# A change to a kernel

A Trainium2 kernel in raw Bass for eight cores. Each change is traced through the code before it is run; then its result is given, and at the end why.

## The inputs

From the reference program:

~~~python
kernel_name = 'mk_adaln_d1_jaxref_r4_85a4fd'
_drawn_inputs = setup_inputs
def setup_inputs(seed: int=0):
    np.random.seed(seed)
    _w = jnp.asarray
    def _L0_attn_setup():
        import jax, jax.numpy as jnp
        import numpy as np
        B, SQ, H = (2, 512, 512)
        NH = 16
        HN = H // NH
        key = jax.random.key(seed)
        ks = jax.random.split(key, 6)
        query = jax.random.normal(ks[0], (B, SQ, H), dtype=jnp.float32)
        k_in = jax.random.normal(ks[1], (B, SQ, H), dtype=jnp.float32)
        v_in = jax.random.normal(ks[2], (B, SQ, H), dtype=jnp.float32)
        Wqkv = jax.random.normal(ks[3], (3 * H, H), dtype=jnp.float32) * (1.0 / np.sqrt(H))
        Wproj = jax.random.normal(ks[4], (H, H), dtype=jnp.float32) * (1.0 / np.sqrt(H))
        bproj = jnp.zeros((H,), dtype=jnp.float32)
        return {'query': query, 'key': k_in, 'value': v_in, 'Wqkv': Wqkv, 'Wproj': Wproj, 'bproj': bproj}
    _L0_attn_in = _L0_attn_setup()
    def _L0_ffn_setup():
        import jax, jax.numpy as jnp
        import numpy as np
        DIM = 512
        HID = 1408
        ZERO_POINT = 128.0
        def _qlinear(x, wq, scale):
            W = (wq.astype(jnp.float32) - ZERO_POINT) * scale[:, None]
            return jnp.einsum('bsd,hd->bsh', x, W)
        key = jax.random.key(seed)
        ks = jax.random.split(key, 7)
        B, S = (4, 512)
        sg = jax.random.uniform(ks[1], (HID,)) * (0.02 / np.sqrt(DIM)) + 0.0001
        su = jax.random.uniform(ks[3], (HID,)) * (0.02 / np.sqrt(DIM)) + 0.0001
        sd = jax.random.uniform(ks[5], (DIM,)) * (0.02 / np.sqrt(HID)) + 0.0001
        return {'x': jax.random.normal(ks[0], (B, S, DIM), dtype=jnp.float32), 'wq_gate': jax.random.randint(ks[2], (HID, DIM), 0, 64, dtype=jnp.int32), 's_gate': sg, 'wq_up': jax.random.randint(ks[4], (HID, DIM), 0, 64, dtype=jnp.int32), 's_up': su, 'wq_down': jax.random.randint(ks[6], (DIM, HID), 0, 64, dtype=jnp.int32), 's_down': sd}
    _L0_ffn_in = _L0_ffn_setup()
    _L0_c = _w((lambda *s: np.random.randn(*s).astype(np.float32) * 0.05)(2, 512))
    _L0_wmod = _w((lambda *s: np.random.randn(*s).astype(np.float32) * 0.05)(512, 6 * 512) * 512 ** (-0.5))
    _d = {'L0_attn_query': _L0_attn_in['query'], 'L0_attn_key': _L0_attn_in['key'], 'L0_attn_value': _L0_attn_in['value'], 'L0_attn_Wqkv': _L0_attn_in['Wqkv'], 'L0_attn_Wproj': _L0_attn_in['Wproj'], 'L0_attn_bproj': _L0_attn_in['bproj'], 'L0_ffn_wq_gate': _L0_ffn_in['wq_gate'], 'L0_ffn_s_gate': _L0_ffn_in['s_gate'], 'L0_ffn_wq_up': _L0_ffn_in['wq_up'], 'L0_ffn_s_up': _L0_ffn_in['s_up'], 'L0_ffn_wq_down': _L0_ffn_in['wq_down'], 'L0_ffn_s_down': _L0_ffn_in['s_down'], 'L0_c': _L0_c, 'L0_wmod': _L0_wmod}
    _x0 = _d['L0_attn_query']
    _d['L0_attn_query'] = jax.random.normal(jax.random.fold_in(jax.random.key(seed), 1), (2, 1024, 512), dtype=_x0.dtype)
    del _x0
    return _d
def setup_inputs(seed=0):
    import zlib
    import numpy as np
    out = dict(_drawn_inputs(seed))
    spreads = {'L0_attn_bproj': (0.0, 0.334)}
    factors = {'L0_attn_Wqkv': 3.369,
     'L0_attn_Wproj': 3.366,
     'L0_ffn_s_gate': 8.0,
     'L0_ffn_s_up': 8.0,
     'L0_ffn_s_down': 8.0}
    for name, (base, spread) in spreads.items():
        noise = np.random.default_rng([zlib.crc32(name.encode()), seed]).standard_normal(out[name].shape)
        drawn = base * np.exp(spread * noise) if base else spread * noise
        out[name] = jnp.asarray(drawn.astype(out[name].dtype))
    for name, factor in factors.items():
        out[name] = (out[name] * factor).astype(out[name].dtype)
    return out
~~~

## The kernel

This version passes the check below. Parts that the changes do not touch are left out, as marked.

~~~python
import numpy as np
import concourse.bass as bass
import concourse.mybir as mybir
from concourse.bass_utils import run_bass_kernel_spmd
FP32 = mybir.dt.float32
FP32R = mybir.dt.float32r
INT32 = mybir.dt.int32
ALU = mybir.AluOpType
ACT = mybir.ActivationFunctionType
AX = mybir.AxisListType
CORES = 8
P = 128
B, SEQ, D = 2, 1024, 512
NTOK = B * SEQ
NH, HD = 16, 32
QUARTERS = CORES // B
OWN = SEQ // QUARTERS
OT = OWN // P
KT = D // P
CH_HEADS = NH // B
HG = P // HD
NHG = CH_HEADS // HG
NG = B * NHG
KV = CH_HEADS * HD
HID = 1408
HT = HID // P
BANK = 512
CH = BANK
NCH = NTOK // CH
CT = CH // P
NKT = SEQ // P
NMOD = 6
CA, SA, GA, GB, CB, SB = range(NMOD)
MOD_COLUMNS = (1, 0, 2, 5, 4, 3)
EPS = 1e-5
GATE_FLOOR = 0.25
ZERO_POINT = 128.0
EXACT_R = 2048.0
NORM = float(np.float32(1.0) / np.sqrt(np.float32(HD)))
USES = [("P", 0, CA), ("S", 0, CA), ("P", 0, SA), ("S", 0, SA), ("K", 0, 0), ("K", 0, 1), ("Q", 0, 0), ("V", 0, 0), ("V", 0, 1),
# ... lines 41 to 43 left out
USE_AT = {use: n for n, use in enumerate(USES)}
STAGED = [use for use in USES if use[0] in "KQ"]
K_ROWS, Q_ROWS = (0, 0, 1), (0, 1, 0)
STACK = len(K_ROWS) * HD
ROUNDS = HG * OT * 2
UNITS = NG * NKT
PAIRS = UNITS // 2
PSLOTS = 4
PROJ_AT = {3 * NKT: 0, 3 * NKT + 2: 1}
LOW_ORDER = (2, 0, 3, 1)
CLOCK_STEPS = 6
PIECES = 8
PIECES_IN = {u: 1 for u in range(UNITS - 3 * PIECES, UNITS)}
assert sum(PIECES_IN.values()) == 3 * PIECES
ROUND_ORDER = [(g, h, qt, half) for b in range(B) for half in range(2)
               for g in range(b * NHG, (b + 1) * NHG) for h in range(HG) for qt in range(OT)]
FIRST_ROUND = {ch: ch * NHG * HG * OT for ch in range(NCH)}
LAST_ROUND = {g: max(n for n, r in enumerate(ROUND_ORDER) if r[0] == g) for g in range(NG)}
ROUNDS_IN = {("V", 1, 0): 5, ("P", 1, GA): 1, ("V", 1, 1): 5, ("P", 1, GB): 1, ("K", 2, 0): 2, ("K", 2, 1): 2,
             ("Q", 2, 0): 3, ("V", 2, 0): 5, ("V", 2, 1): 5, ("S", 2, GA): 1, ("S", 2, GB): 1, ("K", 3, 0): 1,
             ("K", 3, 1): 2, ("V", 3, 0): 6, ("P", 3, CB): 1, ("V", 3, 1): 6, ("P", 3, SB): 1}
TURN_X = (("V", 0, 0), ("V", 1, 0), ("K", 2, 1))
SECOND_SPLIT = (("V", 0, 0), ("V", 1, 0), ("Q", 2, 0))
VECTOR_SPLIT = 3
STATS_AT = (None, ("Q", 0, 0), ("K", 1, 1))
NORM_AT = (("K", 0, 1), ("K", 1, 0), ("V", 1, 1))
FIRST_TURN = ("K", 3, 0)
TURN_AT = NKT - 2
WP_HI_AT = (1, 2, 3, 4)
WP_LO_AT = (3, 3, 4, 5)
STEP_ROUNDS = (2, 2, 2, 2, 2, 2, 0, 0) + (2, 2, 0, 0, 0, 0, 0, 0)
assert sum(ROUNDS_IN.values()) + sum(STEP_ROUNDS) == NG * ROUNDS
def build(nc, x, cT, wmod, wq, wk, wv, wproj, bproj, wg, sg, wu, su, wd, sd, out):
    base = (nc.sbuf_base + 31) // 32 * 32
    mark = [base]
    def place(name, shape, dtype, at=None):
        size = 4 * int(np.prod(shape[1:]))
        where = mark[0] if at is None else at
        t = nc.alloc_sbuf_tensor_at(name, shape, dtype, offset=where)
        if at is None:
            mark[0] = where + (size + 31) // 32 * 32
        return t, where
# ... lines 86 to 101 left out
    nmax, _ = place("nmax", [P, 2, HG, OT], FP32)
    wmax, _ = place("wmax", [P, 3, PIECES], FP32)
    wmax1, _ = place("wmax1", [P, 1], FP32)
    wmax_row, _ = place("wmax_row", [1, P], FP32)
    wmax_all, _ = place("wmax_all", [1, 1], FP32)
    wide, _ = place("wide", [1, 1], INT32)
    k_stack, q_stack, at_kst, at_qst = [], [], [], []
    for b in range(B):
        t, at = place(f"k_stack{b}", [P, NHG, HG, SEQ], FP32R)
        k_stack.append(t), at_kst.append(at)
        t, at = place(f"q_stack{b}", [P, NHG, HG, OWN], FP32R)
# ... lines 113 to 126 left out
    q_stage, _ = place("q_stage", [P, 2, CH], FP32R, at=at_wraw + 8 * KT * KV)
    gate_raw, _ = place("gate_raw", [P, 2, D], FP32, at=at_wraw + 8 * KT * KV)
    early_end = mark[0]
    assert early_end <= nc.sbuf_usable_end, (early_end, nc.sbuf_usable_end)
    mark[0] = early
    wp_raw, _ = place("wp_raw", [P, NG, D], FP32)
    wp_lo, _ = place("wp_lo", [P, NG, D], FP32R, at=early)
    wp_hi, _ = place("wp_hi", [P, NG, D], FP32R)
    assert 4 * NG * D <= 4 * CT * D
    ffn_at = []
    for j in range(2):
        ffn_at.append(place(f"ffn_raw{j}", [P, HT * D], INT32)[1])
    ffn_at.append(at_kst[0])
    ctx, _ = place("ctx", [P, OWN], FP32)
    rden, _ = place("rden", [P, OWN], FP32)
    ctx_hi, _ = place("ctx_hi", [P, 2, OWN], FP32R)
    ctx_lo, _ = place("ctx_lo", [P, 2, OWN], FP32R)
    bproj_bc, _ = place("bproj_bc", [P, D], FP32)
    sd_bc, _ = place("sd_bc", [P, D], FP32)
    assert mark[0] <= at_gates
    psum2, _ = place("psum2", [P, 2, HG, OWN], FP32, at=at_wraw)
    assert 2 * HG * OWN <= 2 * KT * KV
    ffn_raw = [place(f"ffn_int{j}", [P, HT * D], INT32, at=ffn_at[j])[0] for j in range(3)]
    ffn_w = [place(f"ffn_w{j}", [P, HT * D], FP32, at=ffn_at[j])[0] for j in range(3)]
    ffn_w_r = [place(f"ffn_w_r{j}", [P, HT * D], FP32R, at=ffn_at[j])[0] for j in range(3)]
    x1, _ = place("x1", [P, OT, D], FP32, at=at_kst[0] + 4 * HT * D)
    assert HT * D + OT * D <= NHG * HG * SEQ
    hs, _ = place("hs", [P, 2, HT, OWN], FP32R, at=at_kst[1])
    xs, _ = place("xs", [P, 2, KT, OWN], FP32R, at=at_kst[1] + 8 * HT * OWN)
    assert 2 * (HT + KT) * OWN <= NHG * HG * SEQ
    gsil, _ = place("gsil", [P, 2, OWN], FP32, at=at_v)
    gated, _ = place("gated", [P, 2, OWN], FP32, at=at_v + 8 * OWN)
    x2full, _ = place("x2full", [P, KT, OWN], FP32, at=at_v + 16 * OWN)
    xn2, _ = place("xn2", [P, OT, D], FP32, at=at_wmod)
    yy, _ = place("yy", [P, OT, D], FP32, at=at_wmod + 4 * OT * D)
    S = nc.alloc_psum_tensor("S", [P, HG, BANK], FP32)
    M = nc.alloc_psum_tensor("M", [P, 2, BANK], FP32)
    A = nc.alloc_psum_tensor("A", [P, 2, BANK], FP32)
    def sem(name):
        return nc.alloc_semaphore(name)
    c_loaded, small_loaded, own_loaded, wp_loaded, rows_loaded, stored = (sem(n) for n in (
        "c_loaded", "small_loaded", "own_loaded", "wp_loaded", "rows_loaded", "stored"))
    k_restacked = [sem(f"k_restacked{ch}") for ch in range(NCH)]
    q_restacked = [sem(f"q_restacked{b}") for b in range(B)]
    x_loaded = [sem(f"x_loaded{i}") for i in range(2)]
    w_loaded = [sem(f"w_loaded{i}") for i in range(3)]
    wmod_loaded = [sem(f"wmod_loaded{i}") for i in range(2)]
    ffn_loaded = [sem(f"ffn_loaded{j}") for j in range(3)]
    consts_ready, selectors_ready, pool_chain, dve_chain, cond_ready = (sem(n) for n in (
        "consts_ready", "selectors_ready", "pool_chain", "dve_chain", "cond_ready"))
    var_ready, rstd_ready, xn_ready, xT_ready = (sem(n) for n in ("var_ready", "rstd_ready", "xn_ready", "xT_ready"))
    hT_hi_ready, hT_full_ready, hT_lo_ready = (sem(n) for n in ("hT_hi_ready", "hT_full_ready", "hT_lo_ready"))
    w_hi_ready, w_lo_ready = ([sem(f"{n}{i}") for i in range(3)] for n in ("w_hi_ready", "w_lo_ready"))
    use_done, part_hi = sem("use_done"), sem("part_hi")
    bank_free = [sem(f"bank_free{i}") for i in range(2)]
    ones_ready, max_ready, max_done, nmax_ready, m_turned, mrow_ready = (sem(n) for n in (
        "ones_ready", "max_ready", "max_done", "nmax_ready", "m_turned", "mrow_ready"))
    scores_ready, exp_done, pair_done, pv_done, den_done = (sem(n) for n in (
        "scores_ready", "exp_done", "pair_done", "pv_done", "den_done"))
    rden_ready, ctx_ready, ctx_hi_ready, ctx_lo_ready = (sem(n) for n in (
        "rden_ready", "ctx_ready", "ctx_hi_ready", "ctx_lo_ready"))
    wp_gated, wp_hi_ready, wp_lo_ready, proj_ready, gates_sized, gates_ready, residual_ready = (sem(n) for n in (
        "wp_gated", "wp_hi_ready", "wp_lo_ready", "proj_ready", "gates_sized", "gates_ready", "residual_ready"))
    conv_ready, wide_conv_ready, rows_scaled = sem("conv_ready"), sem("wide_conv_ready"), sem("rows_scaled")
    wmax_ready, wmax_reduced, wmax_spread, wide_ready = (sem(n) for n in (
        "wmax_ready", "wmax_reduced", "wmax_spread", "wide_ready"))
    x1_ready, var2_ready, rstd2_ready, xn2_ready, x2T_ready, x2_hi, x2_full, x2_lo, x2_hi_late, x2_full_late, x2_lo_late = (sem(n) for n in (
        "x1_ready", "var2_ready", "rstd2_ready", "xn2_ready", "x2T_ready", "x2_hi", "x2_full", "x2_lo", "x2_hi_late", "x2_full_late", "x2_lo_late"))
    gate_done, up_done, silu_done, gated_ready, h_hi, h_lo, h_lo_last, down_done, y_scaled = (sem(n) for n in (
        "gate_done", "up_done", "silu_done", "gated_ready", "h_hi", "h_lo", "h_lo_last", "down_done", "y_scaled"))
    y_ready = [sem(f"y_ready{tt}") for tt in range(OT)]
    def wait(eng, semaphore, value):
        if value > 0:
            eng.wait_ge(semaphore, value)
    KINDS = ("K", "Q", "V")
    COPIED = 16 * len(K_ROWS) * HG
    def staging(use):
        kind, _, i = use
        return q_stage if kind == "Q" else stage[:, i, :, :]
    def restack_keys(eng, ch, rows):
        wait_evacuated(eng, ("K", ch, NHG - 1))
        at = ch % (NCH // B) * CH
        for row in rows:
            for h in range(HG):
                to = k_stack[ch // (NCH // B)][HD * row:HD * (row + 1), :, h, at:at + CH]
                of = stage[HD * h:HD * (h + 1), :, K_ROWS[row], :]
                eng.dma_start(to.bitcast(FP32), of.bitcast(FP32)).then_inc(k_restacked[ch], 16)
    def restack_queries(eng, b, rows):
        wait_evacuated(eng, ("Q", b * (NCH // B), 0))
        for row in rows:
            for h in range(HG):
                to = q_stack[b][HD * row:HD * (row + 1), :, h, :]
                of = q_stage[HD * h:HD * (h + 1), Q_ROWS[row], :].rearrange("d (g t) -> d g t", g=NHG)
                eng.dma_start(to.bitcast(FP32), of.bitcast(FP32)).then_inc(q_restacked[b], 16)
    def rounds_in(use):
        first = sum(ROUNDS_IN.get(u, 0) for u in USES[:USE_AT[use]])
        return range(first, first + ROUNDS_IN.get(use, 0))
    TURNED = rounds_in(FIRST_TURN).stop
    assert LAST_ROUND[0] < TURNED
    def rounds_of(u):
        first = sum(ROUNDS_IN.values()) + sum(STEP_ROUNDS[:u])
        return range(first, first + sum(STEP_ROUNDS[u:u + 1]))
    def sums_to(j):
        return sum(not direct(before) for before in range(j + 1))
    def direct(j):
        return 2 * j % NKT == NKT - 2
    def pieces_of(u):
        first = sum(PIECES_IN.get(before, 0) for before in range(u))
        return range(first, first + PIECES_IN.get(u, 0))
    def uses_of(ch):
        return [use for use in USES if use[1] == ch]
    def wait_evacuated(eng, use):
        n = USE_AT[use]
        eng.wait_ge(bank_free[n % 2], n // 2 + 1)
    def by_width(eng, program, wide_weights, weights):
        eng.wait_ge(wide_ready, 1)
        is_wide = eng.value_load(wide[0:1, 0:1])
        with eng.If(is_wide == 0):
            program(weights)
        with eng.Else():
            program(wide_weights)
    def if_wide(eng, program):
        eng.wait_ge(wide_ready, 1)
        is_wide = eng.value_load(wide[0:1, 0:1])
        with eng.If(is_wide != 0):
            program()
    columns_done, columns_ready = sem("columns_done"), sem("columns_ready")
    def gate_bank(ht):
        return A[:, 0, 0:OWN] if ht == 0 else S[:, ht % 2, 0:OWN]
    def up_bank(ht):
        return A[:, 1, 0:OWN] if ht == 0 else S[:, 2 + ht % 2, 0:OWN]
# ... lines 258 to 260 left out
    def _(sp):
        def load_x(ch):
            wait(sp, xT_ready, (ch - 1) * KT)
            sp.dma_start(xin[:, ch % 2, :, :], x[ch]).then_inc(x_loaded[ch % 2], 16)
        def load_mod(n):
            wait(sp, use_done, USE_AT[next(use for use in USES if use[0] == "P" and use[2] == n - 2)] + 1 if n >= 2 else 0)
            sp.dma_start(wmod_sb[:, n % 2, :, :], wmod[n]).then_inc(wmod_loaded[n % 2], 16)
        def load_w(part):
            sp.dma_start(w_raw[:, part, :, :], (wk, wq, wv)[part]).then_inc(w_loaded[part], 16)
        sp.dma_start(cond_in[:, :, :], cT).then_inc(c_loaded, 16)
        load_x(0)
        load_mod(CA)
# ... lines 273 to 277 left out
        load_mod(GA)
        load_mod(GB)
        load_x(2)
        restack_keys(sp, 0, range(2))
        restack_queries(sp, 0, range(2))
        load_x(3)
        restack_keys(sp, 1, range(2))
        load_mod(CB)
        load_mod(SB)
        restack_keys(sp, 2, range(2))
        restack_queries(sp, 1, range(2))
        sp.wait_ge(xT_ready, 3 * KT)
        sp.dma_start(wp_raw[:, :, :], wproj).then_inc(wp_loaded, 16)
        restack_keys(sp, 3, range(2))
        sp.wait_ge(use_done, len(USES))
        sp.dma_start(ffn_raw[0][:, :], wg).then_inc(ffn_loaded[0], 16)
        sp.dma_start(ffn_raw[1][:, :], wu).then_inc(ffn_loaded[1], 16)
        sp.dma_start(bproj_bc[:, :], bproj.rearrange("(o n) -> o n", o=1).broadcast_to([P, D])).then_inc(rows_loaded, 16)
        sp.dma_start(sd_bc[:, :], sd.rearrange("(o n) -> o n", o=1).broadcast_to([P, D])).then_inc(rows_loaded, 16)
        sp.wait_ge(scores_ready, NHG * NKT)
        sp.dma_start(x1[:, :, :], x[0][:, 0:OT, :]).then_inc(own_loaded, 16)
        sp.dma_start(ffn_raw[2][:, :], wd).then_inc(ffn_loaded[2], 16)
        def reload_weights():
            sp.wait_ge(conv_ready, 3 * PIECES)
            for j, w in enumerate((wg, wu, wd)):
                sp.dma_start(ffn_raw[j][:, :], w).then_inc(ffn_loaded[j], 16)
        if_wide(sp, reload_weights)
        for tt in range(OT):
            sp.wait_ge(y_ready[tt], 1)
            sp.dma_start(out[tt * P:(tt + 1) * P, :], yy[:, tt, :]).then_inc(stored, 16)
        sp.wait_ge(stored, 16 * OT)
    @block.tensor
    def _(pe):
        def mod_partial(n, bank):
            for kt in range(KT):
                rows = slice(HD * kt, HD * (kt + 1))
                mm = pe.matmul(bank[rows, :], cond[:, kt, :], wmod_sb[:, n % 2, kt, :], start=True, stop=True, tile_position=(0, HD * kt))
            return mm
        def mod_sum(n, bank):
            if n in (GA, GB):
                return pe.matmul(bank, own_row[:, :], partial[:, n % 2, :], start=True, stop=True)
            for jt in range(KT):
                mm = pe.matmul(bank[:, jt * B:(jt + 1) * B], partial[:, n % 2, jt * P:(jt + 1) * P], quarter[:, 0:B], start=True, stop=True)
            return mm
        def turn_x(ch, tiles):
            pe.wait_ge(xn_ready, ch + 1)
            for kt in tiles:
                wait(pe, hT_full_ready, (ch - 1) * KT + kt + 1)
                if ch > VECTOR_SPLIT:
                    pe.wait_ge(hT_hi_ready, (ch - 1) * KT + kt + 1)
                for i in range(CT):
                    mm = pe.transpose(S[:, kt, i * P:(i + 1) * P], xin[:, ch % 2, i, kt * P:(kt + 1) * P], ident[:, :])
                mm.then_inc(xT_ready, 1)
        def three(target, left, right, kt, first, last):
            (left_hi, left_lo), (right_hi, right_lo) = left, right
            pe.matmul(target, left_lo, right_hi, start=first, stop=False)
            pe.matmul(target, left_hi, right_lo, start=False, stop=False)
            return pe.matmul(target, left_hi, right_hi, start=False, stop=last)
        def keys_high(n, tiles, rounds):
            _, ch, i = USES[n]
            for kt in tiles:
                pe.wait_ge(hT_hi_ready, ch * KT + kt + 1)
                for w in (w_hi, w_lo):
                    pe.matmul(A[:, n % 2, :], w[:, 0, kt, i * P:(i + 1) * P], hT_hi[:, ch % 2, kt, :], start=(kt == 0 and w is w_hi), stop=False)
                key_rounds(rounds, kt)
        def key_rounds(rounds, step):
            for left in rounds[step * len(rounds) // (2 * KT):(step + 1) * len(rounds) // (2 * KT)]:
                max_scores(left)
        def keys_low(n, rounds):
            _, ch, i = USES[n]
            for kt in range(KT):
                pe.wait_ge(hT_lo_ready, ch * KT + kt + 1)
                mm = pe.matmul(A[:, n % 2, :], w_hi[:, 0, kt, i * P:(i + 1) * P], hT_lo[:, ch % 2, kt, :], start=False, stop=(kt == KT - 1))
                if kt == KT - 1:
                    mm.then_inc(use_done, 1)
                key_rounds(rounds, KT + kt)
# ... lines 354 to 397 left out
        def max_scores(n):
# ... lines 399 to 408 left out
            pe.matmul(M[:, n % 2, :], q_stack[b][0:STACK, hg, h, qt * P:(qt + 1) * P],
                      k_stack[b][0:STACK, hg, h, half * BANK:(half + 1) * BANK], start=True, stop=True).then_inc(max_ready, 1)
        def turn_m(g, rounds):
            pe.wait_ge(nmax_ready, g + 1)
            pe.wait_ge(max_done, rounds)
            wait(pe, mrow_ready, g)
            for r in range(HG * OT):
                h, qt = r // OT, r % OT
                mm = pe.transpose(M[0:1, r // 4, r % 4 * P:(r % 4 + 1) * P], nmax[:, g % 2, h, qt:qt + 1], ident[:, :])
            mm.then_inc(m_turned, 1)
        def scores(u):
            g, kt = u // NKT, u % NKT
            b, hg = g // NHG, g % NHG
            if kt == 0:
                pe.wait_ge(mrow_ready, g + 1)
                pe.wait_ge(ones_ready, g + 1)
            wait(pe, exp_done, u - 1)
            for h in range(HG):
                mm = pe.matmul(S[:, u % 2 * 2 + h // 2, h % 2 * OWN:(h % 2 + 1) * OWN], k_stack[b][0:STACK + 1, hg, h, kt * P:(kt + 1) * P],
                               q_stack[b][0:STACK + 1, hg, h, :], start=True, stop=True)
            mm.then_inc(scores_ready, 1)
        def pv(u):
            g, kt = u // NKT, u % NKT
            b, hg = g // NHG, g % NHG
            pe.wait_ge(exp_done, u + 1)
            if kt == 0:
                wait(pe, ctx_ready, (g - 1) * OT)
            for h in range(HG):
                at = (hg * HG + h) * HD
                mm = pe.matmul(A[HD * h:HD * (h + 1), g % 2, 0:OWN], v[:, b * NKT + kt, at:at + HD], probs[:, u % PSLOTS, h, :],
                               start=(kt == 0), stop=(kt == NKT - 1), tile_position=(0, HD * h), skip_group_check=True)
            mm.then_inc(pv_done, 1)
        def den(j, tiles=range(2)):
# ... lines 442 to 448 left out
            for t, term in enumerate(terms):
                for h in range(HG):
                    mm = pe.matmul(A[HD * h:HD * (h + 1), g % 2, OWN:2 * OWN], ones[:, :], term[:, h, :],
                                   start=False, stop=(last and t == len(terms) - 1), tile_position=(0, HD * h), skip_group_check=True)
            if tiles[-1] == 1:
                mm.then_inc(den_done, 1)
        def proj(g):
            if g == 0:
                pe.wait_ge(wp_lo_ready, NG)
                pe.wait_ge(mrow_ready, NG)
            for tt in range(OT):
                pe.wait_ge(ctx_lo_ready, g * OT + tt + 1)
                tokens = slice(tt * P, (tt + 1) * P)
                three(M[:, tt, :], [c[:, g % 2, tokens] for c in (ctx_hi, ctx_lo)], [w[:, g, :] for w in (wp_hi, wp_lo)],
                      g, g == 0, g == NG - 1).then_inc(proj_ready, 1)
        def keep_clock(steps, bank):
            for _ in range(steps):
                pe.matmul(bank, ident[:, :], ident[:, :], start=True, stop=True)
        pe.wait_ge(consts_ready, 1)
        keep_clock(28, M[:, 0, 0:P])
# ... lines 469 to 522 left out
        for at, n in enumerate((CB, SB)):
# ... lines 524 to 530 left out
        def ffn(weights):
            def typed(a):
                return a if weights is ffn_w_r else a.bitcast(FP32)
            if weights is ffn_w:
                pe.wait_ge(wide_conv_ready, 3)
            gate_w, up_w, down_w = weights
            gate_w, up_w = (w[:, :].rearrange("p (t n) -> p t n", t=KT) for w in (gate_w, up_w))
            down_w = down_w[:, :].rearrange("p (t n) -> p t n", t=HT)
            def gate_up(ht, w, bank):
                for h in range(2):
                    for kt in range(KT):
                        mm = pe.matmul(bank, w[:, kt, ht * P:(ht + 1) * P], typed(xs[:, h, kt, :]),
                                       start=(h + kt == 0), stop=(h * kt == KT - 1))
                return mm
            def down(ht, tt, parts=range(2)):
                for h in parts:
                    if ht < HT - 1:
                        pe.wait_ge((h_hi, h_lo)[h], ht + 1)
                    else:
                        pe.wait_ge((h_hi, h_lo_last)[h], (HT, 1)[h])
                    mm = pe.matmul(M[:, tt, :], typed(hs[:, h, ht, tt * P:(tt + 1) * P]), down_w[:, ht, :],
                                   start=(h + ht == 0), stop=(h * ht == HT - 1))
                return mm
            for h, order in enumerate((range(KT), LOW_ORDER)):
                for n, kt in enumerate(order):
                    if kt < KT // 2:
                        pe.wait_ge((x2_hi, x2_lo)[h], kt + 1)
                    else:
                        pe.wait_ge((x2_hi_late, x2_lo_late)[h], kt + 1 - KT // 2)
                    for w, bank, done in ((gate_w, gate_bank(0), gate_done), (up_w, up_bank(0), up_done)):
                        mm = pe.matmul(bank, w[:, kt, 0:P], typed(xs[:, h, kt, :]), start=(h + n == 0), stop=(h * n == KT - 1))
                        if h * n == KT - 1:
                            mm.then_inc(done, 1)
            pe.wait_ge(x2_full, KT // 2)
            pe.wait_ge(x2_full_late, KT // 2)
            for ht in range(1, HT):
                wait(pe, silu_done, ht - 1)
                gate_up(ht, gate_w, gate_bank(ht)).then_inc(gate_done, 1)
                wait(pe, gated_ready, ht - 1)
                gate_up(ht, up_w, up_bank(ht)).then_inc(up_done, 1)
                if ht == 2:
                    pe.wait_ge(conv_ready, 3 * PIECES)
                    pe.wait_ge(x1_ready, 1)
                if ht >= 2:
                    for tt in range(OT):
                        down(ht - 2, tt)
            for tt in range(OT):
                down(HT - 2, tt)
            for tt in range(OT):
                down(HT - 1, tt, (0,))
            for tt in range(OT):
                down(HT - 1, tt, (1,)).then_inc(down_done, 1)
        pe.wait_ge(conv_ready, 2 * PIECES)
        pe.wait_ge(ctx_ready, NG * OT)
        pe.wait_ge(columns_ready, 2)
        by_width(pe, ffn, ffn_w, ffn_w_r)
    @block.scalar
    def _(act):
        act.dma_start(sg_col[:, :], sg).then_inc(small_loaded, 16)
        act.dma_start(su_col[:, :], su).then_inc(small_loaded, 16)
        act.wait_ge(c_loaded, 16)
        act.wait_ge(consts_ready, 1)
        nc.scalar.activation(cond[:, :, 0:B], cond_in[:, :, :], ACT.Silu).then_inc(cond_ready, 1)
        def high_w(part):
            act.wait_ge(w_loaded[part], 16)
            nc.scalar.activation(w_hi[:, part, :, :], w_raw[:, part, :, :], ACT.Copy).then_inc(w_hi_ready[part], 1)
        def split_x(ch, tiles):
            if ch == 0:
                for n in (CA, SA):
                    wait_evacuated(act, ("S", 0, n))
            wait(act, use_done, USE_AT[("V", ch - 2, 1)] + 1 if ch >= 2 else 0)
            for kt in tiles:
                n = ch * KT + kt
                b = ch // (NCH // B)
                act.wait_ge(xT_ready, n + 1)
                nc.scalar.activation(hT_full[:, ch % 2, kt, :], S[:, kt, :], ACT.Identity, bias=modcol[:, SA, kt, b:b + 1],
                                     scale=modcol[:, CA, kt, b:b + 1]).then_inc(hT_full_ready, 1)
                if ch < VECTOR_SPLIT:
                    continue
                nc.scalar.activation(hT_hi[:, ch % 2, kt, :], S[:, kt, :], ACT.Identity, bias=modcol[:, SA, kt, b:b + 1],
                                     scale=modcol[:, CA, kt, b:b + 1]).then_inc(hT_hi_ready, 1)
        def evacuate(n):
            kind, ch, i = USES[n]
            bank = A[:, n % 2, :]
            if kind == "S" and i not in (GA, GB):
                return
            act.wait_ge(use_done, n + 1)
            if kind == "P":
                wait(act, use_done, next((USE_AT[u] + 1 for u in USES if u[0] == "S" and u[2] == i - 2), 0))
                nc.scalar.activation(partial[:, i % 2, :], bank, ACT.Copy).then_inc(bank_free[n % 2], 1)
            elif kind in "KQ":
                if kind == "K" and ch > 0:
                    act.wait_ge(k_restacked[ch - 1], COPIED)
                if kind == "Q" and ch > 0:
                    act.wait_ge(q_restacked[0], COPIED)
                act.wait_ge(w_lo_ready[2 if kind == "Q" else i], 1)
                nc.scalar.activation(staging(USES[n])[:, 0, :], bank, ACT.Copy, scale=NORM if kind == "Q" else 1.0).then_inc(part_hi, 1)
            elif kind == "V":
                at = ch * CT + 2 * i
                nc.scalar.activation(v[:, at:at + 2, :], bank.rearrange("p (t n) -> p t n", t=2), ACT.Copy).then_inc(bank_free[n % 2], 1)
            else:
                act.wait_ge(q_restacked[1], COPIED)
                nc.scalar.activation(gate_raw[:, i - GA, :], bank, ACT.Copy).then_inc(bank_free[n % 2], 1)
        def copy_m(g):
            act.wait_ge(m_turned, g + 1)
            nc.scalar.activation(q_stack[g // NHG][STACK:STACK + 1, g % NHG, :, :].rearrange("p h t -> p (h t)"),
                                 M[0:1, :, :].rearrange("p h t -> p (h t)"), ACT.Copy).then_inc(mrow_ready, 1)
        def convert_weights(n):
            j, piece = n // PIECES, n % PIECES
            at = slice(piece * HT * D // PIECES, (piece + 1) * HT * D // PIECES)
            act.wait_ge(wmax_ready, n + 1)
            nc.scalar.activation(ffn_w_r[j][:, at], ffn_raw[j][:, at], ACT.Copy, bias=-ZERO_POINT).then_inc(conv_ready, 1)
        def high_ctx(g):
            for half in range(OT):
                at = slice(half * P, (half + 1) * P)
                act.wait_ge(ctx_ready, g * OT + half + 1)
                wait(act, proj_ready, (g - 1) * OT)
                nc.scalar.activation(ctx_hi[:, g % 2, at], ctx[:, at], ACT.Copy).then_inc(ctx_hi_ready, 1)
        for use in uses_of(0)[:4]:
            evacuate(USE_AT[use])
        high_w(0)
        split_x(0, range(KT))
        high_w(1)
        high_w(2)
        for ch in range(NCH):
            for use in uses_of(ch)[4 if ch == 0 else 0:]:
                evacuate(USE_AT[use])
                if ch + 1 < NCH:
                    if use == TURN_X[ch]:
                        split_x(ch + 1, range(2))
                    if use == SECOND_SPLIT[ch]:
                        split_x(ch + 1, range(2, KT))
                if use == FIRST_TURN:
                    copy_m(0)
                behind = USES[USE_AT[use] - 1]
                if behind[0] == "K" and behind[2] == NHG - 1:
                    restack_keys(act, ch, range(2, 3))
                if behind[0] == "Q":
                    restack_queries(act, ch // (NCH // B), range(2, 3))
        for u in range(UNITS):
            g, kt = u // NKT, u % NKT
            act.wait_ge(scores_ready, u + 1)
            wait(act, pv_done, u - PSLOTS + 1)
            if u >= PSLOTS:
                j = (u - PSLOTS) // 2
                if direct(j):
                    act.wait_ge(den_done, j + 1)
                else:
                    act.wait_ge(pair_done, sums_to(j))
            nc.scalar.activation(probs[:, u % PSLOTS, :, :].rearrange("p h t -> p (h t)"),
                                 S[:, u % 2 * 2:u % 2 * 2 + 2, :].rearrange("p h t -> p (h t)"), ACT.Exp).then_inc(exp_done, 1)
            if u in WP_HI_AT:
                part = WP_HI_AT.index(u)
                act.wait_ge(wp_gated, 1)
                nc.scalar.activation(wp_hi[:, part, :], wp_raw[:, part, :], ACT.Copy).then_inc(wp_hi_ready, 1)
            if kt == TURN_AT and g + 1 < NG:
                copy_m(g + 1)
            if kt == 5 and g >= 1:
                high_ctx(g - 1)
            for n in pieces_of(u - 1):
                if n < 2 * PIECES:
                    convert_weights(n)
        high_ctx(NG - 1)
        for n in range(2 * PIECES, 3 * PIECES):
            convert_weights(n)
        act.wait_ge(columns_ready, 2)
        for part, ready in ((xs[:, 0, :, :], x2_hi), (x2full, x2_full)):
            for kt in range(KT // 2):
                act.wait_ge(x2T_ready, KT + kt + 1)
                nc.scalar.activation(part[:, kt, :], S[:, kt, 0:OWN], ACT.Identity,
                                     bias=modcol[:, SB, kt, 0:1], scale=modcol[:, CB, kt, 0:1]).then_inc(ready, 1)
        act.wait_ge(xn2_ready, OT)
        nc.scalar.activation(x1[:, :, :], M[:, :, :], ACT.Copy).then_inc(x1_ready, 1)
        act.wait_ge(small_loaded, 32)
        for ht in range(HT + 1):
            if ht < HT:
                act.wait_ge(gate_done, ht + 1)
                wait(act, gated_ready, ht - 1)
                nc.scalar.activation(gsil[:, ht % 2, :], gate_bank(ht), ACT.Silu, scale=sg_col[:, ht:ht + 1]).then_inc(silu_done, 1)
            if ht >= 1:
                act.wait_ge(gated_ready, ht)
                nc.scalar.activation(hs[:, 0, ht - 1, :], gated[:, (ht - 1) % 2, :], ACT.Copy).then_inc(h_hi, 1)
    @block.vector
    def _(dve):
        links = [0]
        def link(instruction):
            links[0] += 1
            instruction.then_inc(dve_chain, 1)
            dve.wait_ge(dve_chain, links[0])
        def stats_x(ch, tiles=range(CT)):
            dve.wait_ge(x_loaded[ch % 2], 16 * (ch // 2 + 1))
            wait(dve, rstd_ready, ch)
            for i in tiles:
                last = nc.vector.bn_stats(stats[:, i, :], xin[:, ch % 2, i, :])
            if tiles[-1] < CT - 1:
                return
            link(last)
            for i in range(CT):
                last = nc.vector.bn_aggr(meanvar[:, i, :], stats[:, i, :])
            last.then_inc(var_ready, 1)
        def norm_x(ch):
            dve.wait_ge(rstd_ready, ch + 1)
            for i in range(CT):
                last = nc.vector.tensor_scalar(xin[:, ch % 2, i, :], xin[:, ch % 2, i, :], meanvar[:, i, 0:1], rstd[:, i:i + 1],
                                               ALU.subtract, ALU.mult)
            last.then_inc(xn_ready, 1)
        def copy_columns(n, bank):
            return nc.vector.tensor_scalar(modcol[:, n, :, :].rearrange("p t b -> p (t b)"), bank[:, 0:KT * B],
                                           1.0 if n in (CA, CB) else 0.0, None, ALU.add)
        def evacuate(n):
            kind, ch, i = USES[n]
            bank = A[:, n % 2, :]
            if kind == "S" and i not in (GA, GB):
                dve.wait_ge(use_done, n + 1)
                copy_columns(i, bank).then_inc(bank_free[n % 2], 1)
            if kind in "KQ":
                to = staging(USES[n])
                dve.wait_ge(part_hi, STAGED.index(USES[n]) + 1)
                nc.vector.scalar_tensor_tensor(to[:, 1, :], bank, NORM if kind == "Q" else 1.0, to[:, 0, :].bitcast(FP32),
                                               ALU.mult, ALU.subtract).then_inc(bank_free[n % 2], 1)
        def take_max(n):
            g, h, qt, half = ROUND_ORDER[n]
            dve.wait_ge(max_ready, n + 1)
            nc.vector.tensor_reduce(half_max[:, g, h, qt, half:half + 1], M[:, n % 2, :], AX.X, ALU.max).then_inc(max_done, 1)
            if n == LAST_ROUND[g]:
                dve.wait_ge(max_done, n + 1)
                wait(dve, m_turned, g - 1)
                nc.vector.tensor_reduce(nmax[:, g % 2, :, :], half_max[:, g, :, :, :], AX.X, ALU.max, negate=True).then_inc(nmax_ready, 1)
        def low_w():
            dve.wait_ge(w_hi_ready[0], 1)
            nc.vector.tensor_tensor(w_lo[:, 0, :, :], w_raw[:, 0, :, :], w_hi[:, 0, :, :].bitcast(FP32), ALU.subtract).then_inc(w_lo_ready[0], 1)
        def split_x(ch):
            def high(kt):
                dve.wait_ge(hT_full_ready, ch * KT + kt + 1)
                nc.vector.tensor_copy(hT_hi[:, ch % 2, kt, :], hT_full[:, ch % 2, kt, :]).then_inc(hT_hi_ready, 1)
            high(0)
            high(1)
            for kt in range(KT):
                dve.wait_ge(hT_hi_ready, ch * KT + kt + 1)
                nc.vector.tensor_tensor(hT_lo[:, ch % 2, kt, :], hT_full[:, ch % 2, kt, :], hT_hi[:, ch % 2, kt, :].bitcast(FP32),
                                        ALU.subtract).then_inc(hT_lo_ready, 1)
                if kt + 2 < KT:
                    high(kt + 2)
        def invert(g, half):
            at = slice(half * P, (half + 1) * P)
            dve.wait_ge(den_done, (g + 1) * NKT // 2)
            nc.vector.reciprocal(rden[:, at], A[:, g % 2, OWN + at.start:OWN + at.stop]).then_inc(rden_ready, 1)
        def scale_ctx(g, half):
            at = slice(half * P, (half + 1) * P)
            dve.wait_ge(pv_done, (g + 1) * NKT)
            dve.wait_ge(rden_ready, g * OT + half + 1)
            wait(dve, ctx_hi_ready, g * OT)
            wait(dve, ctx_lo_ready, g * OT)
            nc.vector.tensor_tensor(ctx[:, at], A[:, g % 2, at], rden[:, at], ALU.mult).then_inc(ctx_ready, 1)
        def low_ctx(g, half):
            at = slice(half * P, (half + 1) * P)
            dve.wait_ge(ctx_hi_ready, g * OT + half + 1)
            nc.vector.tensor_tensor(ctx_lo[:, g % 2, at], ctx[:, at], ctx_hi[:, g % 2, at].bitcast(FP32), ALU.subtract).then_inc(ctx_lo_ready, 1)
        gate_rows, gate_in = (t[:, :, :].rearrange("p g n -> p (g n)") for t in (gates, gate_raw))
        def size_gates():
            for n in (GA, GB):
                wait_evacuated(dve, ("S", 2, n))
            link(nc.vector.scalar_tensor_tensor(gate_rows, gate_in, -1.0, gate_in, ALU.mult, ALU.max))
        def sign_gates():
            nc.vector.tensor_scalar(gate_rows, gate_rows, GATE_FLOOR, 2.0, ALU.max, ALU.mult)
            nc.vector.tensor_scalar(gate_in, gate_in, 0.0, -0.5, ALU.is_ge, ALU.add).then_inc(gates_sized, 1)
        def scale_rows():
            dve.wait_ge(rows_loaded, 32)
            dve.wait_ge(gates_ready, 1)
            nc.vector.tensor_tensor(sd_bc[:, :], sd_bc[:, :], gates[:, 1, :], ALU.mult)
            nc.vector.tensor_tensor(bproj_bc[:, :], bproj_bc[:, :], gates[:, 0, :], ALU.mult).then_inc(rows_scaled, 1)
        def size_weights(j, piece):
            at = slice(piece * HT * D // PIECES, (piece + 1) * HT * D // PIECES)
            dve.wait_ge(ffn_loaded[j], 16)
            nc.vector.tensor_reduce(wmax[:, j, piece:piece + 1], ffn_raw[j][:, at], AX.X, ALU.max, apply_absolute_value=True).then_inc(wmax_ready, 1)
        def largest_weights():
            dve.wait_ge(wmax_ready, 3 * PIECES)
            nc.vector.tensor_reduce(wmax1[:, :], wmax[:, :, :], AX.XY, ALU.max).then_inc(wmax_reduced, 1)
        def find_width():
            dve.wait_ge(wmax_spread, 16)
            link(nc.vector.tensor_reduce(wmax_all[:, :], wmax_row[:, :], AX.X, ALU.max))
            nc.vector.tensor_scalar(wide[:, :], wmax_all[:, :], EXACT_R - ZERO_POINT, None, ALU.is_gt).then_inc(wide_ready, 1)
        def restore_weights():
            for j in range(3):
                dve.wait_ge(ffn_loaded[j], 32)
                nc.vector.tensor_scalar(ffn_w[j][:, :], ffn_raw[j][:, :], -ZERO_POINT, None, ALU.add).then_inc(wide_conv_ready, 1)
        dve.wait_ge(consts_ready, 1)
        link(nc.vector.tensor_reduce(quarter[:, :], ident[:, :].rearrange("p (j r) -> p r j", j=KT), AX.X, ALU.add))
        nc.vector.tensor_copy(own_row[:, :], quarter[:, 0:1].broadcast_to([P, P])).then_inc(selectors_ready, 2)
        stats_x(0)
        norm_x(0)
        for use in uses_of(0)[:4]:
            evacuate(USE_AT[use])
        low_w()
        split_x(0)
        stats_x(1, range(CT // 2))
        for ch in range(NCH):
            for use in uses_of(ch)[4 if ch == 0 else 0:]:
                for n in rounds_in(use):
                    take_max(n)
                evacuate(USE_AT[use])
                if use == ("K", 0, 0):
                    stats_x(1, range(CT // 2, CT))
                if use in NORM_AT:
                    norm_x(1 + NORM_AT.index(use))
# ... lines 836 to 843 left out
        for u in range(UNITS):
# ... lines 845 to 853 left out
            if u == 2 * NKT + 2:
                scale_rows()
            for n in pieces_of(u):
                size_weights(n // PIECES, n % PIECES)
        largest_weights()
        for step, half in ((invert, 0), (scale_ctx, 0), (invert, 1), (low_ctx, 0), (scale_ctx, 1), (low_ctx, 1)):
# ... lines 860 to 870 left out
        for at, n in enumerate((CB, SB)):
            copy_columns(n, A[:, 0, at * KT * B:(at + 1) * KT * B]).then_inc(columns_ready, 1)
        dve.wait_ge(columns_ready, 2)
        for n, kt in enumerate(range(KT // 2, KT)):
            dve.wait_ge(x2T_ready, KT + kt + 1)
            nc.vector.tensor_scalar(x2full[:, kt, :], S[:, kt, 0:OWN], modcol[:, CB, kt, 0:1],
                                    modcol[:, SB, kt, 0:1], ALU.mult, ALU.add).then_inc(x2_full_late, 1)
            dve.wait_ge(x2_full_late, n + 1)
            nc.vector.tensor_copy(xs[:, 0, kt, :], x2full[:, kt, :]).then_inc(x2_hi_late, 1)
# ... lines 880 to 897 left out
        for tt in range(1, OT):
            nc.vector.tensor_tensor(yy[:, tt, :], yy[:, tt, :], x1[:, tt, :], ALU.add).then_inc(y_ready[tt], 1)
    @block.gpsimd
    def _(pool):
        links = [0]
        def link(instruction):
            links[0] += 1
            instruction.then_inc(pool_chain, 1)
            pool.wait_ge(pool_chain, links[0])
# ... lines 907 to 912 left out
        def root(tiles, ready):
            link(nc.gpsimd.tensor_scalar(var_eps[:, tiles], meanvar[:, tiles, 1], EPS, None, ALU.add))
            nc.gpsimd.tensor_tensor(rstd[:, tiles], var_eps[:, tiles], minus_half[:, tiles], ALU.pow).then_inc(ready, 1)
        def low_x(ch):
            for kt in range(KT):
                n = ch * KT + kt
                pool.wait_ge(hT_hi_ready, n + 1)
                pool.wait_ge(hT_full_ready, n + 1)
                nc.gpsimd.tensor_tensor(hT_lo[:, ch % 2, kt, :], hT_full[:, ch % 2, kt, :], hT_hi[:, ch % 2, kt, :].bitcast(FP32),
                                        ALU.subtract).then_inc(hT_lo_ready, 1)
        def ones_row(g):
            nc.gpsimd.memset(k_stack[g // NHG][STACK:STACK + 1, g % NHG, :, :].bitcast(FP32), 1.0).then_inc(ones_ready, 1)
            pool.wait_ge(ones_ready, g + 1)
# ... lines 926 to 928 left out
        for ch in range(NCH):
            pool.wait_ge(var_ready, ch + 1)
            root(slice(0, CT), rstd_ready)
            if ch == 0:
                for part in (1, 2):
# ... lines 934 to 947 left out
        for j in range(PAIRS):
            if not direct(j):
                pool.wait_ge(exp_done, 2 * j + 2)
                wait(pool, den_done, j - 1)
                nc.gpsimd.tensor_tensor(psum2[:, j % 2, :, :], probs[:, 2 * j % PSLOTS, :, :], probs[:, (2 * j + 1) % PSLOTS, :, :],
                                        ALU.add).then_inc(pair_done, 1)
            for part in range(NG):
                if WP_LO_AT[part] == j:
                    pool.wait_ge(wp_hi_ready, part + 1)
                    nc.gpsimd.tensor_tensor(wp_lo[:, part, :], wp_raw[:, part, :], wp_hi[:, part, :].bitcast(FP32), ALU.subtract).then_inc(wp_lo_ready, 1)
            if j == 11:
                pool.wait_ge(own_loaded, 16)
                pool.wait_ge(rows_scaled, 1)
                for tt in range(OT):
                    nc.gpsimd.tensor_tensor(x1[:, tt, :], x1[:, tt, :], bproj_bc[:, :], ALU.add).then_inc(residual_ready, 1)
        pool.wait_ge(wmax_reduced, 1)
        with nc.allow_non_contiguous_dma("a single column"):
            pool.dma_start(wmax_row[:, :], wmax1[:, :]).then_inc(wmax_spread, 16)
        for tt in range(OT):
            pool.wait_ge(var2_ready, tt + 1)
            root(slice(tt, tt + 1), rstd2_ready)
        for kt in range(KT // 2):
            pool.wait_ge(x2_hi, kt + 1)
# ... lines 971 to 976 left out
        pool.wait_ge(y_scaled, 1)
        nc.gpsimd.tensor_tensor(yy[:, 0, :], yy[:, 0, :], x1[:, 0, :], ALU.add).then_inc(y_ready[0], 1)
    block.__exit__(None, None, None)
def split_inputs(a):
    def columns(w, tiles):
        return np.ascontiguousarray(w.reshape(tiles, P, -1).transpose(1, 0, 2))
# ... lines 983 to 995 left out
    for core in range(CORES):
        batch, quarter = core // QUARTERS, core % QUARTERS
        batches = [batch, 1 - batch]
        own = slice(quarter * OWN, (quarter + 1) * OWN)
        tokens = np.concatenate([np.concatenate([x[b, own], x[b, :own.start], x[b, own.stop:]]) for b in batches])
        m = dict(shared)
# ... lines 1002 to 1009 left out
INPUTS = ("x", "cT", "wmod", "wq", "wk", "wv", "wproj", "bproj", "wg", "sg", "wu", "su", "wd", "sd")
def build_program(shapes):
    nc = bass.Bass("TRN2", target_bir_lowering=False)
    args = [nc.dram_tensor(name, shape, dtype, kind="ExternalInput").ap() for name, shape, dtype in shapes]
    out = nc.dram_tensor("out", (OWN, D), FP32, kind="ExternalOutput").ap()
    build(nc, *args, out)
    return nc
def kernel(**inputs):
    maps = split_inputs({name: np.asarray(a) for name, a in inputs.items()})
    nc = build_program([(name, maps[0][name].shape, mybir.dt.from_np(maps[0][name].dtype)) for name in INPUTS])
    result = run_bass_kernel_spmd(nc, maps, core_ids=list(range(CORES)))
    out = np.empty((B, SEQ, D), np.float32)
    for core in range(CORES):
        batch, quarter = core // QUARTERS, core % QUARTERS
        out[batch, quarter * OWN:(quarter + 1) * OWN] = result.results[core]["out"]
    return out
~~~

## The check

Each version is built for the chip and then run in the instruction-level simulator with its race detector on. The run must end, and the outputs must be finite and agree with the reference within bounds. A version can fail by a data race, a semaphore race, a deadlock, NaN or inf, wrong values, a read of memory that it has not written, or a refusal by the build. The simulator fills memory that was never written with NaN and refuses most reads of bytes that still belong to an earlier tile. The race detector takes semaphore waits and drains, with what follows from them, as order. Queue order serves between TensorE's matmuls and transposes, except in the row-tile case below; on another engine it does not order a compute instruction's write after an earlier compute instruction's read, whatever the distance. It also counts as data races, when nothing orders them, two engines on one PSUM bank and 32-partition quadrant, reads included; two matmuls from different row tiles of one tiling mode into one bank and quadrant; and two Pool instructions in which different Q7 cores both read or both write the same 16 partitions, the cores being counted from each operand's start partition. A wait on an engine's compute instruction covers its earlier compute instructions. Most reads of SBUF or PSUM bytes last written under another tensor's name are refused, padding included.

## Change 1, to the kernel above

~~~diff
--- before.py
+++ after.py
@@ -147,6 +147,7 @@
     psum2, _ = place("psum2", [P, 2, HG, OWN], FP32, at=at_wraw)
     assert 2 * HG * OWN <= 2 * KT * KV
     ffn_raw = [place(f"ffn_int{j}", [P, HT * D], INT32, at=ffn_at[j])[0] for j in range(3)]
+    ffn_bits = [place(f"ffn_bits{j}", [P, HT * D], mybir.dt.uint32, at=ffn_at[j])[0] for j in range(3)]
     ffn_w = [place(f"ffn_w{j}", [P, HT * D], FP32, at=ffn_at[j])[0] for j in range(3)]
     ffn_w_r = [place(f"ffn_w_r{j}", [P, HT * D], FP32R, at=ffn_at[j])[0] for j in range(3)]
     x1, _ = place("x1", [P, OT, D], FP32, at=at_kst[0] + 4 * HT * D)
@@ -187,7 +188,7 @@
         "rden_ready", "ctx_ready", "ctx_hi_ready", "ctx_lo_ready"))
     wp_gated, wp_hi_ready, wp_lo_ready, proj_ready, gates_sized, gates_ready, residual_ready = (sem(n) for n in (
         "wp_gated", "wp_hi_ready", "wp_lo_ready", "proj_ready", "gates_sized", "gates_ready", "residual_ready"))
-    conv_ready, wide_conv_ready, rows_scaled = sem("conv_ready"), sem("wide_conv_ready"), sem("rows_scaled")
+    wide_conv_ready, rows_scaled = sem("wide_conv_ready"), sem("rows_scaled")
     wmax_ready, wmax_reduced, wmax_spread, wide_ready = (sem(n) for n in (
         "wmax_ready", "wmax_reduced", "wmax_spread", "wide_ready"))
     x1_ready, var2_ready, rstd2_ready, xn2_ready, x2T_ready, x2_hi, x2_full, x2_lo, x2_hi_late, x2_full_late, x2_lo_late = (sem(n) for n in (
@@ -298,7 +299,7 @@
         sp.dma_start(x1[:, :, :], x[0][:, 0:OT, :]).then_inc(own_loaded, 16)
         sp.dma_start(ffn_raw[2][:, :], wd).then_inc(ffn_loaded[2], 16)
         def reload_weights():
-            sp.wait_ge(conv_ready, 3 * PIECES)
+            sp.wait_ge(wmax_ready, 3 * PIECES)
             for j, w in enumerate((wg, wu, wd)):
                 sp.dma_start(ffn_raw[j][:, :], w).then_inc(ffn_loaded[j], 16)
         if_wide(sp, reload_weights)
@@ -569,7 +570,7 @@
                 wait(pe, gated_ready, ht - 1)
                 gate_up(ht, up_w, up_bank(ht)).then_inc(up_done, 1)
                 if ht == 2:
-                    pe.wait_ge(conv_ready, 3 * PIECES)
+                    pe.wait_ge(wmax_ready, 3 * PIECES)
                     pe.wait_ge(x1_ready, 1)
                 if ht >= 2:
                     for tt in range(OT):
@@ -580,7 +581,7 @@
                 down(HT - 1, tt, (0,))
             for tt in range(OT):
                 down(HT - 1, tt, (1,)).then_inc(down_done, 1)
-        pe.wait_ge(conv_ready, 2 * PIECES)
+        pe.wait_ge(wmax_ready, 2 * PIECES)
         pe.wait_ge(ctx_ready, NG * OT)
         pe.wait_ge(columns_ready, 2)
         by_width(pe, ffn, ffn_w, ffn_w_r)
@@ -635,11 +636,6 @@
             act.wait_ge(m_turned, g + 1)
             nc.scalar.activation(q_stack[g // NHG][STACK:STACK + 1, g % NHG, :, :].rearrange("p h t -> p (h t)"),
                                  M[0:1, :, :].rearrange("p h t -> p (h t)"), ACT.Copy).then_inc(mrow_ready, 1)
-        def convert_weights(n):
-            j, piece = n // PIECES, n % PIECES
-            at = slice(piece * HT * D // PIECES, (piece + 1) * HT * D // PIECES)
-            act.wait_ge(wmax_ready, n + 1)
-            nc.scalar.activation(ffn_w_r[j][:, at], ffn_raw[j][:, at], ACT.Copy, bias=-ZERO_POINT).then_inc(conv_ready, 1)
         def high_ctx(g):
             for half in range(OT):
                 at = slice(half * P, (half + 1) * P)
@@ -687,12 +683,7 @@
                 copy_m(g + 1)
             if kt == 5 and g >= 1:
                 high_ctx(g - 1)
-            for n in pieces_of(u - 1):
-                if n < 2 * PIECES:
-                    convert_weights(n)
         high_ctx(NG - 1)
-        for n in range(2 * PIECES, 3 * PIECES):
-            convert_weights(n)
         act.wait_ge(columns_ready, 2)
         for part, ready in ((xs[:, 0, :, :], x2_hi), (x2full, x2_full)):
             for kt in range(KT // 2):
@@ -802,14 +793,15 @@
         def size_weights(j, piece):
             at = slice(piece * HT * D // PIECES, (piece + 1) * HT * D // PIECES)
             dve.wait_ge(ffn_loaded[j], 16)
-            nc.vector.tensor_reduce(wmax[:, j, piece:piece + 1], ffn_raw[j][:, at], AX.X, ALU.max, apply_absolute_value=True).then_inc(wmax_ready, 1)
+            nc.vector.tensor_scalar(ffn_w_r[j][:, at], ffn_bits[j][:, at], -ZERO_POINT, None, ALU.add, ALU.max,
+                                    accum_out=wmax[:, j, piece:piece + 1]).then_inc(wmax_ready, 1)
         def largest_weights():
             dve.wait_ge(wmax_ready, 3 * PIECES)
             nc.vector.tensor_reduce(wmax1[:, :], wmax[:, :, :], AX.XY, ALU.max).then_inc(wmax_reduced, 1)
         def find_width():
             dve.wait_ge(wmax_spread, 16)
             link(nc.vector.tensor_reduce(wmax_all[:, :], wmax_row[:, :], AX.X, ALU.max))
-            nc.vector.tensor_scalar(wide[:, :], wmax_all[:, :], EXACT_R - ZERO_POINT, None, ALU.is_gt).then_inc(wide_ready, 1)
+            nc.vector.tensor_scalar(wide[:, :], wmax_all[:, :], EXACT_R, None, ALU.is_gt).then_inc(wide_ready, 1)
         def restore_weights():
             for j in range(3):
                 dve.wait_ge(ffn_loaded[j], 32)
~~~

### Trace

1. Hunks in order.
   - Adds `ffn_bits[j]`, uint32 `[P, HT * D]`, at `ffn_at[j]`, the same bytes as `ffn_int{j}`, `ffn_w{j}` and `ffn_w_r{j}`.
   - Drops semaphore `conv_ready`.
   - `reload_weights` on SP waits `wmax_ready` 24.
   - PE inside `ffn` at `ht == 2` waits `wmax_ready` 24.
   - PE before `by_width` waits `wmax_ready` 16.
   - ACT loses the `convert_weights` definition and both of its call loops.
   - `size_weights` on DVE becomes a `tensor_scalar` from `ffn_bits` to `ffn_w_r`, with `accum_out` into `wmax`.
   - `find_width` compares against `EXACT_R` instead of `EXACT_R - ZERO_POINT`.

2. Sizes. HT = 1408/128 = 11, so HT*D = 5632 elements, and a piece is 5632/8 = 704 elements, 2816 bytes. NG = 4, NKT = 8, UNITS = 32, so `PIECES_IN` gives one piece to each of u = 8 to 31. Then n = u - 8: u = 8 is j 0 piece 0, u = 16 is j 1 piece 0, u = 31 is j 2 piece 7. The new `place` calls pass `at=`, so `mark[0]` does not move and no space is taken.

3. Do the moved waits count correctly? Each piece raises `wmax_ready` by 1 on DVE alone: 8 after j = 0, 16 after j = 1, 24 after j = 2. PE waits 16 before reading `ffn_w_r[0]` and `ffn_w_r[1]`, then 24 before its first `down`, which reads `ffn_w_r[2]`. The increment now sits on the instruction that writes `ffn_w_r`. The order of these writes before the PE reads is kept by those two waits.

4. Does the reload race with the conversion? SP waits `wmax_ready` 24 and also `wide_ready`, which comes after every piece. The DMAs then write `ffn_raw[j]` and raise `ffn_loaded[j]` to 32, for which `restore_weights` waits. On the wide path PE waits `wide_conv_ready` 3. No PE read of `ffn_w_r` exists on that path. This closes.

5. Waits lost with the removed ACT block: each `conv_ready` increment also covered ACT's earlier exps and copies for PE. What does PE write next? `gate_bank(0)` is `A[:, 0, 0:OWN]` and `up_bank(0)` is `A[:, 1, 0:OWN]`. Their last reads are DVE's `scale_ctx` and `invert` reads plus the column copies, covered by `ctx_ready` 8 and `columns_ready` 2. The S banks are written from ht = 1, after `x2_full` and `x2_full_late`. M is written by `down` after `x1_ready`. No access hung on the old wait there.

6. Is the arithmetic right? The drawn weights lie in 0 to 63. Read as uint32 they are the same numbers, and adding -128 gives -128 to -65, exact in fp32; the fp32r output stays within the 2048 that `EXACT_R` allows. The accumulated maximum is about -65, or 0 should the accumulator start there. `is_gt` 2048 gives 0, the narrow branch. For a negative int32 the unsigned view becomes a huge value and selects the wide branch, which is the evident reason for the view and for dropping `apply_absolute_value`. The threshold of 2048 on shifted values admits raw values up to 2176, whose shifted magnitude is at most 2048. The values are sound.

7. Is the new operand form legal? The input, output and accumulator are all in SBUF with 4-byte elements, at 32-byte-aligned bases; pieces start at multiples of 2816 bytes. The Trainium skill's Vector scalar-operands page states that the instruction that reads the accumulator rejects int32 tensors. `wmax` is FP32, so that warning does not reach the accumulator's target. The main input is uint32, converted to fp32 as any stream element. The output covers exactly the bytes of its input, element for element, at the same width and with the same pattern.

8. Could 2x_2P mode spoil the in-place write? The two patterns coincide exactly, so each port reads an element before writing that same element. The Trainium skill's warning concerns partial overlap, and it also says the accumulator form does not enter the 2-port modes. This closes.

9. `accum_out` makes two engine instructions. `largest_weights` waits `wmax_ready` 24, on the same semaphore the combined call raises. The `wmax` column is written before that read, on the increment's ordinary meaning of completion.

10. Who writes the bytes under the name `ffn_bits{j}` before the first read? The writers of this region, for j = 0:
   - SP: `sp.dma_start(ffn_raw[0][:, :], wg)`, where `ffn_raw[0]` was placed as `ffn_int0`.
   - DVE: `size_weights`, writing `ffn_w_r0`.
   - DVE on the wide path: `restore_weights`, writing `ffn_w0`.
   
   No line writes `ffn_bits0`. The new read is `ffn_bits[j][:, at]`, first at u = 8, bytes 0 to 2815 per partition of `ffn_at[0]`. Those bytes were last written by the DMA under `ffn_int0`.

11. Does a view rescue it? A `.bitcast(...)` on a tensor's access pattern keeps the tensor, as `k_stack` uses with FP32. Here the uint32 view is a separate tensor from `place`, which calls `nc.alloc_sbuf_tensor_at` with its own name. The check refuses most reads of bytes last written under another tensor's name, so the shared address does not help.

12. Did the version before follow that rule in this region? `tensor_reduce` and the ACT conversion read `ffn_raw`, written by DMA under that name. PE read `ffn_w_r`, written by ACT under that name. `restore_weights` read `ffn_raw` after the reload and wrote `ffn_w`, which PE read in the wide branch. Each read matched its last writer; the new read is the first mismatch. Lines left out after the DVE loop cannot supply a matching write, since the mandatory order is the printed DMA, then `dve.wait_ge(ffn_loaded[j], 16)`, then the read; and no printed hunk adds a writer.

13. Do j = 1 and j = 2 behave alike? `ffn_bits1` at u = 16 follows a DMA under `ffn_int1`. `ffn_bits2` at u = 24 follows one under `ffn_int2`, over old `k_stack0` bytes. Both mismatch in the same way, later than u = 8.

14. Weighing. The semaphore counts, orders, values and aliasing shape all hold. The one fault is certain on every schedule: the first `size_weights(0, 0)` reads `ffn_bits0` over bytes that belong to `ffn_int0`. It comes before any output is formed. The remaining doubt is whether the builder accepts this accumulator form, which no printed line contradicts. The forecast is a refused read of another tensor's bytes.

Verdict before the run: it reads memory that it has not written, or goes out of bounds (chance of passing: 6 in 100).

### Result

The version read memory that it had not written, or went out of bounds.

~~~text
RuntimeError: Attempt to read data for sbuf tensor ffn_bits0_98 (id: 61) accessed memory that's potentially conflicting with
  - ffn_int0_95 (line 82, 
~~~

## Trying a fix

Steps 10 and 11 found it: `ffn_bits0_98` (id 61) is the reader, `ffn_int0_95`, placed at line 82, the owner; the message is cut there. The read needs the tensor the DMA wrote, so a bitcast of `ffn_raw[j]` replaces `ffn_bits[j]` for all three weights.

~~~diff
--- before.py
+++ after.py
@@ -148,5 +148,4 @@
     assert 2 * HG * OWN <= 2 * KT * KV
     ffn_raw = [place(f"ffn_int{j}", [P, HT * D], INT32, at=ffn_at[j])[0] for j in range(3)]
-    ffn_bits = [place(f"ffn_bits{j}", [P, HT * D], mybir.dt.uint32, at=ffn_at[j])[0] for j in range(3)]
     ffn_w = [place(f"ffn_w{j}", [P, HT * D], FP32, at=ffn_at[j])[0] for j in range(3)]
     ffn_w_r = [place(f"ffn_w_r{j}", [P, HT * D], FP32R, at=ffn_at[j])[0] for j in range(3)]
@@ -794,5 +793,5 @@
             at = slice(piece * HT * D // PIECES, (piece + 1) * HT * D // PIECES)
             dve.wait_ge(ffn_loaded[j], 16)
-            nc.vector.tensor_scalar(ffn_w_r[j][:, at], ffn_bits[j][:, at], -ZERO_POINT, None, ALU.add, ALU.max,
+            nc.vector.tensor_scalar(ffn_w_r[j][:, at], ffn_raw[j][:, at].bitcast(mybir.dt.uint32), -ZERO_POINT, None, ALU.add, ALU.max,
                                     accum_out=wmax[:, j, piece:piece + 1]).then_inc(wmax_ready, 1)
         def largest_weights():
~~~

The bitcast keeps the DMA's tensor, so each piece is read under the name that wrote it, and then written as `ffn_w_r`, the name PE reads. Pieces are disjoint; counts and space stay as they were. The first fault may have hidden another: how the accumulator starts and folds with `ALU.max`, or an order that the removed ACT work gave to a left-out line. Both look less likely than a pass. Chance of passing: 85 in 100.

The patched version passed the check.

The pass confirms that the bitcast satisfies the ownership rule, and that the accumulator form, the fp32r output and the moved waits get through the check with these weights. It does not exercise the wide branch, and the patched version was not run on a chip. The patch only quiets the check: address, extent, dtype and wait are those of the failing version. It gives up no overlap and no part of the change.

## Why change 1 failed

The deciding rule is the check's own: most reads of bytes last written under another tensor's name are refused, even at the same address and width, and this one was. Before the change, every reader of the loaded weights, the `tensor_reduce`, ACT's conversion and, on the wide path, `restore_weights`, took `ffn_raw` itself, the tensor that the DMA writes. On a chip, which was not run, this aliasing by itself would do no harm.

The trace in hindsight. The forecast was right. Step 10 decided it, listing the writers of the region from the weight load on; step 11 separated a bitcast from a new tensor, and the pass of the patched version confirms that. Step 10's list leaves out the DMA of `reload_weights`, which on the wide path also writes the region under `ffn_int0`; it comes after every piece's read and does not alter the fault. The pass also settles step 14's doubt about whether the builder takes the `accum_out` form, and supports the moved waits and the in-place write. The wide branch of steps 4 and 6 is not run with weights of 0 to 63. No second fault showed.

To carry over. When a change reinterprets loaded bytes through a newly placed tensor at the same address, list which name last wrote them: this checker refuses most reads under the new name while another name wrote the bytes last, but accepts a `bitcast` of the writer's tensor.
